# A change to a kernel

A Trainium2 kernel in Tile for eight cores. Each change is traced through the code before it is run; then its result is given, and at the end why.

## The inputs

From the reference program:

~~~python
kernel_name = 'mk_flamingo_gated_d1_seqx_r8_158b79'
~~~

The reference program's inputs, by name, type and shape, before any split over the cores:

~~~text
x: bfloat16 [4, 256, 256]
ctx_512: bfloat16 [4, 256, 64]
g_xattn: bfloat16 [1]
g_ffn: bfloat16 [1]
L0_xattn_W_k: bfloat16 [64, 64]
L0_xattn_b_k: bfloat16 [64]
L0_xattn_ln_gamma: bfloat16 [256]
L0_xattn_ln_beta: bfloat16 [256]
L0_ffn_gate_weight: bfloat16 [16, 256]
L0_ffn_e_score_correction_bias: bfloat16 [16]
L0_ffn_gate_w: bfloat16 [16, 128, 256]
L0_ffn_up_w: bfloat16 [16, 128, 256]
L0_ffn_down_w: bfloat16 [16, 256, 128]
L0_ffn_sh_gate_w: bfloat16 [256, 256]
L0_ffn_sh_up_w: bfloat16 [256, 256]
L0_ffn_sh_down_w: bfloat16 [256, 256]
~~~

## The kernel

This version passes the check below.

~~~python
from concourse import mybir
from concourse.libnrt import PhysicalAddress, get_dma_mask_from_physical, logical_to_physical_core_id
FP32 = mybir.dt.float32
BF16 = mybir.dt.bfloat16
ALU = mybir.AluOpType
ACTF = mybir.ActivationFunctionType
AX = mybir.AxisListType
CORES = ("core_a", "core_b", "hbm")
BIG = 1e30
PAD = -3e38
def input_shard_spec():
    return {
        "x": (("core_a", "core_b"), "hbm", None),
        "ctx_512": (("core_a", "core_b"), None, None),
        "L0_ffn_gate_w": (CORES, None, None),
        "L0_ffn_up_w": (CORES, None, None),
        "L0_ffn_down_w": (CORES, None, None),
        "L0_ffn_sh_gate_w": (("core_b", "hbm"), "core_a"),
        "L0_ffn_sh_up_w": (("core_b", "hbm"), "core_a"),
        "L0_ffn_sh_down_w": (("core_b", "hbm"), "core_a"),
    }
def kernel(tc, ins, outs):
    nc = tc.nc
    out = outs[0].rearrange("b (c p) f -> p (b c) f", p=128)
    with (
        tc.sbuf_pool(name="sb", bufs=1) as sb,
        tc.psum_pool(name="psa", bufs=2) as psa,
        tc.psum_pool(name="psb", bufs=4) as psb,
        tc.psum_pool(name="pso", bufs=1) as pso,
        tc.manual_schedule(),
    ):
        build(tc, nc, ins, out, sb, psa, psb, pso)
def build(tc, nc, ins, out, sb, psa, psb, pso):
    v, s, g, pe, sy = nc.vector, nc.scalar, nc.gpsimd, nc.tensor, nc.sync
    groups = [list(range(8))]
    def T(shape, dt, name):
        return sb.tile(shape, dt, name=name)
    def PA(shape, dt, name):
        return psa.tile(shape, dt, name=name, tag="a")
    def PB(shape, dt, name):
        return psb.tile(shape, dt, name=name, tag="b")
    ctx_sb = T([128, 2, 64], BF16, "ctx_sb")
    x_sb = T([128, 256], BF16, "x_sb")
    wk_sb = T([64, 64], BF16, "wk_sb")
    wsh_in = T([64, 3, 128], BF16, "wsh_in")
    wg_in = T([128, 2, 256], BF16, "wg_in")
    wu_in = T([128, 2, 256], BF16, "wu_in")
    wd_in = T([128, 2, 2, 128], BF16, "wd_in")
    gam = T([64, 256], BF16, "gam")
    bet = T([128, 256], BF16, "bet")
    g2 = T([128, 2], BF16, "g2")
    gw_in = T([16, 256], BF16, "gw_in")
    bias = T([128, 16], BF16, "bias")
    sy.dma_start(out=ctx_sb[:], in_=ins["ctx_512"][0].rearrange("(c p) d -> p c d", p=128))
    sy.dma_start(out=x_sb[:], in_=ins["x"][0])
    g.dma_start(out=wk_sb[:], in_=ins["L0_xattn_W_k"][:, :])
    sy.dma_start(out=wg_in[:], in_=ins["L0_ffn_gate_w"].rearrange("n f h -> f n h"))
    sy.dma_start(out=wu_in[:], in_=ins["L0_ffn_up_w"].rearrange("n f h -> f n h"))
    sy.dma_start(out=wd_in[:], in_=ins["L0_ffn_down_w"].rearrange("n (c p) f -> p n c f", p=128))
    sy.dma_start(out=g2[:, 0:1], in_=ins["g_xattn"][:].partition_broadcast(128))
    sy.dma_start(out=g2[:, 1:2], in_=ins["g_ffn"][:].partition_broadcast(128))
    sy.dma_start(out=bet[:], in_=ins["L0_xattn_ln_beta"][:].partition_broadcast(128))
    sy.dma_start(out=gw_in[:], in_=ins["L0_ffn_gate_weight"][:, :])
    sy.dma_start(out=bias[:], in_=ins["L0_ffn_e_score_correction_bias"][:].partition_broadcast(128))
    s.preload_act_table_set("natural_log_exp_and_others")
    ident = T([128, 128], BF16, "ident")
    ones = T([128, 256], BF16, "ones")
    nmn = T([128, 128], BF16, "nmn")
    mhalf = T([128, 1], FP32, "mhalf")
    near = T([128, 3, 256], BF16, "near")
    far = T([128, 4, 256], BF16, "far")
    gpad = T([128, 10], FP32, "gpad")
    gtop = T([128, 16], FP32, "gtop")
    spad = T([128, 20], FP32, "spad")
    stop = T([128, 16], FP32, "stop")
    v.memset(ident[:], 0.0)
    v.memset(nmn[:], -1.0 / 256)
    v.memset(near[:], 0.0)
    v.memset(far[:], 0.0)
    v.memset(ones[:], 1.0)
    v.memset(mhalf[:], -0.5)
    for t in (gpad, gtop, spad, stop):
        v.memset(t[:], PAD)
    g.affine_select(out=ident[:], in_=ident[:], compare_op=ALU.not_equal, fill=1.0,
                    base=0, pattern=[[-1, 128]], channel_multiplier=1)
    g.dma_start(out=gam[:], in_=ins["L0_xattn_ln_gamma"][:].partition_broadcast(64))
    def load_shared(t):
        name = ("gate", "up", "down")[t]
        g.dma_start(out=wsh_in[:, t, :], in_=ins["L0_ffn_sh_%s_w" % name][:, :])
    load_shared(0)
    load_shared(1)
    ag = [T([128, 8, 256], BF16, "ag%d" % n) for n in range(2)]
    au = [T([128, 8, 256], BF16, "au%d" % n) for n in range(2)]
    ad = [T([128, 8, 256], BF16, "ad%d" % n) for n in range(2)]
    ash = T([128, 3, 8, 64], BF16, "ash")
    pat = "R p f -> S p R f"
    with tc.collective(replica_groups=groups, sems=8,
                       shared_outs=[ag[0][:], ag[1][:], au[0][:], au[1][:], ad[0][:], ad[1][:], ash[:], near[:], far[:]]) as cc1:
        def send(k, dst, src, p=pat):
            cc1.remote_dma_broadcast_einops(dst, src, remote_sem=cc1.sems[k], repeat=p)
        load_shared(2)
        pout = [pso.tile([128, 256], FP32, name="pout%d" % h) for h in range(2)]
        def warm(n):
            for _ in range(n):
                pe.matmul(pout[0][:], ident[:], ones[:], start=True, stop=True)
        pnm = PB([64, 1], FP32, "pnm")
        for c in range(2):
            pe.matmul(pnm[:], ctx_sb[:, c, :], nmn[:, 0:1], start=(c == 0), stop=(c == 1))
        nm = T([64, 1], FP32, "nm")
        v.tensor_copy(nm[:], pnm[:])
        pcT = PB([64, 2, 128], BF16, "pcT")
        for c in range(2):
            pe.transpose(pcT[:, c, :], ctx_sb[:, c, :], ident[:])
        pcc = PB([128, 64], FP32, "pcc")
        for c in range(2):
            pe.matmul(pcc[:], nmn[:], ctx_sb[:, c, :], start=(c == 0), stop=(c == 1))
        cc = T([128, 2, 64], BF16, "cc")
        v.tensor_tensor(cc[:], ctx_sb[:], pcc[:].unsqueeze(1).broadcast_to([128, 2, 64]), ALU.add)
        pA = PA([64, 64], FP32, "pA")
        pe.matmul(pA[:], wk_sb[:], wk_sb[:], start=True, stop=True)
        pxT = PB([128, 2, 128], BF16, "pxT")
        for c in range(2):
            pe.transpose(pxT[:, c, :], x_sb[:, c * 128:(c + 1) * 128], ident[:])
        ccT = T([64, 256], BF16, "ccT")
        s.activation(ccT[:], pcT[:].rearrange("p a b -> p (a b)"), ACTF.Identity, bias=nm[:])
        A = T([64, 64], BF16, "A")
        v.tensor_copy(A[:], pA[:])
        xT = T([128, 2, 128], BF16, "xT")
        v.tensor_copy(xT[:], pxT[:])
        mg = [T([128, 2, 128], BF16, "mg%d" % n) for n in range(2)]
        mu = [T([128, 2, 128], BF16, "mu%d" % n) for n in range(2)]
        pg0 = PA([128, 2, 128], BF16, "pg0")
        for c in range(2):
            pe.transpose(pg0[:, c, :], wg_in[:, 0, c * 128:(c + 1) * 128], ident[:])
        s.copy(mg[0][:], pg0[:])
        send(0, ag[0][:], mg[0][:].rearrange("p a b -> p (a b)"))
        st1 = T([128, 6], FP32, "st1")
        mv1 = T([128, 2], FP32, "mv1")
        cvar = T([128, 1], FP32, "cvar")
        v.bn_stats(st1[:], x_sb[:])
        pD = PB([64, 256], FP32, "pD")
        pe.matmul(pD[:], A[:], ccT[:], start=True, stop=True)
        pT1 = PB([64, 128], FP32, "pT1")
        for c in range(2):
            pe.matmul(pT1[:], cc[:, c, :], xT[:, c, :], start=(c == 0), stop=(c == 1))
        pu0 = PA([128, 2, 128], BF16, "pu0")
        for c in range(2):
            pe.transpose(pu0[:, c, :], wu_in[:, 0, c * 128:(c + 1) * 128], ident[:])
        T1 = T([64, 128], BF16, "T1")
        D = T([64, 256], BF16, "D")
        Dg = T([64, 256], BF16, "Dg")
        s.copy(D[:], pD[:])
        v.bn_aggr(mv1[:], st1[:])
        v.tensor_copy(T1[:], pT1[:])
        v.tensor_scalar(cvar[:], mv1[:, 1:2], 1e-5, 256e-6, ALU.add, ALU.mult)
        v.tensor_tensor(Dg[:], D[:], gam[:], ALU.mult)
        v.tensor_copy(mu[0][:], pu0[:])
        send(0, au[0][:], mu[0][:].rearrange("p a b -> p (a b)"))
        gwT = T([128, 2, 16], BF16, "gwT")
        psim = PB([128, 256], FP32, "psim")
        pe.matmul(psim[:], T1[:], D[:], start=True, stop=True)
        warm(0)
        psg = PB([128, 256], FP32, "psg")
        pe.matmul(psg[:], T1[:], Dg[:], start=True, stop=True)
        pgw = PA([128, 2, 16], BF16, "pgw")
        for c in range(2):
            pe.transpose(pgw[:, c, :], gw_in[:, c * 128:(c + 1) * 128], ident[0:16, 0:16])
        pg1 = PA([128, 4, 128], BF16, "pg1")
        for t, src in enumerate((wg_in, wu_in)):
            for c in range(2):
                pe.transpose(pg1[:, 2 * t + c, :], src[:, 1, c * 128:(c + 1) * 128], ident[:])
        tg = T([128, 2], FP32, "tg")
        eg = T([128, 2], FP32, "eg")
        junk = T([128, 256], BF16, "junk")
        ssq = T([128, 4], FP32, "ssq")
        s.activation(eg[:], g2[:], ACTF.Exp, scale=2.0)
        s.activation(junk[:], psim[:], ACTF.Square, accum_out=ssq[:, 0:1])
        s.activation(ssq[:, 1:2], ssq[:, 0:1], ACTF.Ln, bias=cvar[:], scale=1.0 / 256)
        s.activation(ssq[:, 2:3], ssq[:, 1:2], ACTF.Exp, scale=-0.5)
        s.mul(gwT[:], pgw[:], 0.5)
        s.copy(mg[1][:], pg1[:, 0:2, :])
        s.copy(mu[1][:], pg1[:, 2:4, :])
        warm(2)
        plx = PB([128, 2, 16], FP32, "plx")
        for c in range(2):
            pe.matmul(plx[:, 0, :], xT[:, c, :], gwT[:, c, :], start=(c == 0), stop=(c == 1))
        for c in range(2):
            pe.matmul(plx[:, 1, :], ones[:, 0:128], gwT[:, c, :], start=(c == 0), stop=(c == 1))
        md = T([128, 2, 256], BF16, "md")
        pd = PB([128, 2, 256], BF16, "pd")
        for n in range(2):
            for c in range(2):
                pe.transpose(pd[:, n, c * 128:(c + 1) * 128], wd_in[:, n, c, :], ident[:])
        msf = T([128, 1], FP32, "msf")
        xm = T([128, 256], BF16, "xm")
        k0 = T([128, 2], FP32, "k0")
        gs = T([128, 16], FP32, "gs")
        s.copy(gs[:], plx[:, 1, :])
        v.tensor_scalar(eg[:], eg[:], 1.0, None, ALU.add)
        v.tensor_scalar(k0[:, 0:1], mv1[:, 1:2], 1e-5, None, ALU.add)
        v.reciprocal(tg[:], eg[:])
        v.tensor_scalar(tg[:], tg[:], -2.0, 1.0, ALU.mult, ALU.add)
        tga = tg[:, 0:1]
        v.scalar_tensor_tensor(msf[:], tga, 1.0 / 256, mv1[:, 0:1], ALU.mult, ALU.add)
        g.tensor_scalar(xm[:], x_sb[:], msf[:], None, ALU.subtract)
        send(1, ag[1][:], mg[1][:].rearrange("p a b -> p (a b)"))
        send(7, au[1][:], mu[1][:].rearrange("p a b -> p (a b)"))
        tgs = T([128, 2], FP32, "tgs")
        nl0 = T([128, 2, 16], FP32, "nl0")
        v.tensor_scalar(tgs[:, 0:1], tga, 1.0 / 16, None, ALU.mult)
        v.tensor_tensor(k0[:, 1:2], tga, tga, ALU.mult)
        v.tensor_scalar(tgs[:, 1:2], tga, 1.0 / 128, None, ALU.mult)
        v.scalar_tensor_tensor(k0[:, 0:1], k0[:, 1:2], 1.0 / 65536, k0[:, 0:1], ALU.mult, ALU.add)
        y = T([128, 256], FP32, "y")
        v.scalar_tensor_tensor(y[:], psg[:], ssq[:, 2:3], bet[:], ALU.mult, ALU.add)
        nmax = T([128, 1], FP32, "nmax")
        v.tensor_reduce(nmax[:], y[:], AX.X, ALU.max, negate=True)
        e = T([128, 256], BF16, "e")
        esum = T([128, 1], FP32, "esum")
        s.activation(e[:], y[:], ACTF.Exp, bias=nmax[:], accum_out=esum[:])
        warm(3)
        v.scalar_tensor_tensor(nl0[:, 0, :], gs[:], msf[:], plx[:, 0, :], ALU.mult, ALU.subtract)
        dgt = T([128, 128], BF16, "dgt")
        v.tensor_scalar(dgt[:], ident[:], tga, None, ALU.mult)
        v.tensor_copy(md[:], pd[:])
        junk2 = T([128, 256], BF16, "junk2")
        junk3 = T([128, 256], BF16, "junk3")
        see = T([128, 5], FP32, "see")
        s.activation(junk2[:], e[:], ACTF.Square, scale=tgs[:, 0:1], accum_out=see[:, 0:1])
        s.preload_act_table_set("silu_and_others")
        dgS = T([128, 128], BF16, "dgS")
        g.tensor_scalar(dgS[:], ident[:], esum[:], None, ALU.mult)
        v.scalar_tensor_tensor(junk3[:], e[:], tgs[:, 1:2], xm[:], ALU.mult, ALU.mult, accum_out=see[:, 1:2])
        g.tensor_scalar(nl0[:, 1, :], nl0[:, 0, :], esum[:], None, ALU.mult)
        peT = PB([128, 2, 128], BF16, "peT")
        px2 = [PA([128, 128], FP32, "px2a"), PB([128, 128], FP32, "px2b")]
        for c in range(2):
            pe.matmul(px2[c][:], e[:, c * 128:(c + 1) * 128], dgt[:], start=True, stop=False)
        for c in range(2):
            pe.transpose(peT[:, c, :], e[:, c * 128:(c + 1) * 128], ident[:])
        warm(1)
        for c in range(2):
            pe.matmul(px2[c][:], xm[:, c * 128:(c + 1) * 128], dgS[:], start=False, stop=True)
        eT = T([128, 2, 128], BF16, "eT")
        v.scalar_tensor_tensor(see[:, 3:4], esum[:], k0[:, 0:1], see[:, 1:2], ALU.mult, ALU.add)
        v.tensor_copy(eT[:], peT[:])
        v.scalar_tensor_tensor(see[:, 4:5], see[:, 3:4], esum[:], see[:, 0:1], ALU.mult, ALU.add)
        r = T([128, 1], FP32, "r")
        g.tensor_tensor(r[:], see[:, 4:5], mhalf[:], ALU.pow)
        hT = [T([128, 128], BF16, "hT%d" % c) for c in range(2)]
        for c in range(2):
            v.tensor_copy(hT[c][:], px2[c][:])
        pe_l = PB([128, 16], FP32, "pe_l")
        for c in range(2):
            pe.matmul(pe_l[:], eT[:, c, :], gwT[:, c, :], start=(c == 0), stop=(c == 1))
        warm(0)
        msh = T([128, 3, 64], BF16, "msh")
        psh = PA([128, 3, 64], BF16, "psh")
        for t in range(3):
            pe.transpose(psh[:, t, :], wsh_in[:, t, :], ident[0:64, 0:64])
        lx = T([128, 16], FP32, "lx")
        v.scalar_tensor_tensor(lx[:], pe_l[:], tga, nl0[:, 1, :], ALU.mult, ALU.subtract)
        rs = T([128, 2], FP32, "rs")
        v.reciprocal(rs[:, 0:1], esum[:])
        b2 = T([128, 16], FP32, "b2")
        v.tensor_scalar(b2[:], bias[:], 2.0, 1.0, ALU.mult, ALU.add)
        v.tensor_tensor(rs[:, 1:2], rs[:, 0:1], tga, ALU.mult)
        v.tensor_copy(msh[:], psh[:])
        send(3, ash[:], msh[:], "R p t k -> S p t R k")
        send(2, ad[0][:], md[:, 0, :])
        send(4, ad[1][:], md[:, 1, :])
        th = T([128, 16], FP32, "th")
        s.activation(th[:], lx[:], ACTF.Tanh, scale=r[:])
        shv = ash[:].rearrange("p t (c q) k -> p t c (q k)", c=2)
        guv = [[t[n][:].rearrange("p r (k f) -> p r k f", k=2) for t in (ag, au)] for n in range(2)]
        v.tensor_tensor(spad[:, 0:16], th[:], b2[:], ALU.add)
        sv = spad[:, 0:16].rearrange("p (g k) -> p g k", g=4)
        pairs = T([128, 4, 6], FP32, "pairs")
        v.tensor_tensor(pairs[:, :, 0:4].rearrange("p g (a b) -> p g a b", a=2),
                        sv[:, :, 0:2].unsqueeze(3).broadcast_to([128, 4, 2, 2]),
                        sv[:, :, 2:4].unsqueeze(2).broadcast_to([128, 4, 2, 2]), ALU.add)
        v.tensor_tensor(pairs[:, :, 4:6], sv[:, :, 0:4:2], sv[:, :, 1:4:2], ALU.add)
        v.tensor_scalar(th[:], th[:], 1.0, None, ALU.add)
        v.tensor_reduce(gpad[:, 0:4], pairs[:], AX.X, ALU.max)
        x2 = T([128, 256], FP32, "x2")
        for k, n, ts in ((0, 32, (ag[0], au[0])), (1, 16, (ag[1],)), (7, 16, (au[1],)), (2, 16, (ad[0],)),
                         (3, 16, (ash,)), (4, 16, (ad[1],))):
            cc1.wait_inc(cc1.sems[k], n, acquire=[t[:] for t in ts])
        v.max(gtop[:, 6:14], gpad[:])
        v.match_replace(gpad[:], gtop[:, 0:8], gpad[:], BIG)
        v.scalar_tensor_tensor(sv, gpad[:, 0:4].unsqueeze(2).broadcast_to([128, 4, 4]), BIG, sv,
                               ALU.subtract, ALU.add)
        v.max(stop[:, 4:12], spad[:])
        v.match_replace(spad[:], stop[:, 0:8], spad[:], BIG)
        wr = T([128, 16], BF16, "wr")
        wun = T([128, 16], FP32, "wun")
        wsum = T([128, 2], FP32, "wsum")
        v.scalar_tensor_tensor(wr[:], spad[:, 0:16], BIG, th[:], ALU.is_ge, ALU.mult)
        v.scalar_tensor_tensor(wun[:], spad[:, 0:16], BIG, th[:], ALU.is_ge, ALU.mult, accum_out=wsum[:, 0:1])
        order = [(n, q) for n in range(2) for q in range(2)]
        def column(k, i):
            n, q = order[k]
            return 2 * (4 * q + i) + n
        def spread(k):
            c = column(k, 0)
            return wr[:, c:c + 7:2].unsqueeze(2).broadcast_to([128, 4, 128])
        sls = [T([128, 4, 128], BF16, "sl%d" % k) for k in range(4)]
        acts = [T([128, 4, 128], BF16, "act%d" % k) for k in range(4)]
        ats = [T([128, 4, 128], BF16, "actT%d" % k) for k in range(4)]
        tmp = {k: T([128, 4, 128], BF16, "tmp%d" % k) for k in (0, 2, 3)}
        slsh = T([128, 256], BF16, "slsh")
        acs = T([128, 256], BF16, "acs")
        asT = T([128, 2, 128], BF16, "asT")
        mine = [T([128, 128], BF16, "mine%d" % h) for h in range(2)]
        pus = []
        def multiply(k, t, pool, name):
            n, q = order[k]
            pt = pool([128, 4, 128], FP32, name)
            for c in range(2):
                pe.matmul(pt[:], hT[c][:], guv[n][t][:, 4 * q:4 * q + 4, c, :], start=(c == 0), stop=(c == 1))
            return pt
        def gate(k):
            pt = multiply(k, 0, PA, "pgate")
            s.activation(sls[k][:], pt[:], ACTF.Silu, scale=r[:])
        def up(k):
            pus.append(multiply(k, 1, PB, "pup"))
        def flip(k, left):
            pt = [PA([128, 2, 128], BF16, "pactT"), PB([128, 2, 128], BF16, "pactTb")]
            for i in range(4):
                pe.transpose(pt[i // 2][:, i % 2, :], acts[k][:, i, :], ident[:])
            for i, copy in enumerate((left, s.copy)):
                copy(ats[k][:, 2 * i:2 * i + 2, :], pt[i][:])
        def down(k, part=range(4), halves=range(2)):
            n, q = order[k]
            for i, h in [(i, h) for i in part for h in halves]:
                pe.matmul(pout[h][:, 0:128], ats[k][:, i, :], ad[n][:, 4 * q + i, h * 128:(h + 1) * 128],
                          start=(k == 0 and i == 0), stop=False)
        def weigh(k, count=4):
            for i in range(count):
                c = column(k, i)
                v.scalar_tensor_tensor(acts[k][:, i, :], pus[k][:, i, :], wun[:, c:c + 1], sls[k][:, i, :],
                                       ALU.mult, ALU.mult)
        us = {}
        def up_copy(k):
            us[k] = T([128, 4, 128], BF16, "u%d" % k)
            s.copy(us[k][:], pus[k][:])
        gate(0)
        up(0)
        up_copy(0)
        g.tensor_tensor(tmp[0][:], sls[0][:], us[0][:], ALU.mult)
        gate(1)
        up(1)
        gate(2)
        gate(3)
        up(2)
        up_copy(2)
        up(3)
        for k in (2, 3):
            g.tensor_tensor(tmp[k][:], sls[k][:], spread(k), ALU.mult)
        g.tensor_scalar(x2[:], e[:], rs[:, 1:2], None, ALU.mult)
        g.tensor_tensor(x2[:], x2[:], x_sb[:], ALU.add)
        for i in range(4):
            c = column(0, i)
            v.tensor_scalar(acts[0][:, i, :], tmp[0][:, i, :], wun[:, c:c + 1], None, ALU.mult)
        flip(0, s.copy)
        psgu = PB([128, 2, 256], FP32, "psgu")
        for t in range(2):
            for c in range(2):
                pe.matmul(psgu[:, t, :], hT[c][:], shv[:, t, c, :], start=(c == 0), stop=(c == 1))
        s.activation(slsh[:], psgu[:, 0, :], ACTF.Silu, scale=r[:])
        weigh(1)
        down(0, (0, 1))
        v.tensor_scalar(wsum[:, 0:1], wsum[:, 0:1], 2e-20, 0.4, ALU.add, ALU.mult)
        v.tensor_tensor(acts[2][:], tmp[2][:], us[2][:], ALU.mult)
        flip(1, v.tensor_copy)
        down(0, (2, 3))
        pt2 = PA([128, 4, 128], BF16, "pactT2")
        for i in range(4):
            pe.transpose(pt2[:, i, :], acts[2][:, i, :], ident[:])
        s.copy(ats[2][:], pt2[:])
        v.tensor_tensor(acts[3][:], tmp[3][:], pus[3][:], ALU.mult)
        down(1)
        v.scalar_tensor_tensor(acs[:], psgu[:, 1, :], wsum[:, 0:1], slsh[:], ALU.mult, ALU.mult)
        flip(3, v.tensor_copy)
        down(2, halves=(0,))
        pst = PA([128, 2, 128], BF16, "pst")
        for i in range(2):
            pe.transpose(pst[:, i, :], acs[:, i * 128:(i + 1) * 128], ident[:])
        down(2, halves=(1,))
        v.tensor_copy(asT[:], pst[:])
        v.reciprocal(wsum[:, 1:2], wsum[:, 0:1])
        tgr = T([128, 2], FP32, "tgr")
        v.tensor_tensor(tgr[:, 0:1], tg[:, 1:2], r[:], ALU.mult)
        v.tensor_tensor(tgr[:, 1:2], wsum[:, 1:2], tgr[:, 0:1], ALU.mult)
        for h in range(2):
            down(3, halves=(h,))
            for i in range(2):
                pe.matmul(pout[h][:, 0:128], asT[:, i, :], shv[:, 2, i, h * 128:(h + 1) * 128],
                          start=False, stop=(i == 1))
        for h in range(2):
            v.scalar_tensor_tensor(mine[h][:], pout[h][:, 0:128], tgr[:, 1:2], x2[:, h * 128:(h + 1) * 128],
                                   ALU.mult, ALU.add)
        for h in range(2):
            sy.dma_start(out=out[:, 0, h * 128:(h + 1) * 128], in_=mine[h][:])
        for arm in tc.SwitchCoreId([mybir.EngineType.Pool]):
            rank = arm.logical % 8
            phys = [logical_to_physical_core_id(arm.logical - rank + r, arm.node_id_4, trn_type="TRN2") for r in range(8)]
            masks = [get_dma_mask_from_physical(phys[r], phys[0]) for r in range(8)]
            if rank:
                pa = PhysicalAddress.from_phys(phys[0])
                to = near[:, rank - 1, :] if rank < 4 else far[:, rank - 4, :]
                for h in range(2):
                    cc1.remote_dma(to[:, h * 128:(h + 1) * 128], mine[h][:], remote_sem=cc1.sems[5 + rank // 4],
                                   pid=pa.pnc, routing_id=pa.rid, dma_engine_mask=masks[rank])
            else:
                cnt = [2 * sum(bin(m).count("1") for m in ms) for ms in (masks[1:4], masks[4:])]
                cc1.wait_inc(cc1.sems[5], cnt[0], acquire=[near[:]])
                cc1.wait_inc(cc1.sems[6], cnt[1], acquire=[far[:]])
    sy.dma_start(out=out[:, 1:4, :], in_=near[:])
    sy.dma_start(out=out[:, 4:8, :], in_=far[:])
~~~

## The check

Each version is built for the chip and then run in the instruction-level simulator with its race detector on. The run must end, and the outputs must be finite and agree with the reference within bounds. A version can fail by a data race, a semaphore race, a deadlock, NaN or inf, wrong values, a read of memory that it has not written, or a refusal by the build. The simulator fills memory that was never written with NaN and refuses most reads of bytes that still belong to an earlier tile. Tile gives a tile its slot at its first write; tiles of one tag take their slots in the order in which the code first writes them, while other ready work may be reordered; a deadlock over slots is found when the kernel is built. The race detector takes semaphore waits and drains, with what follows from them, as order. Queue order serves between TensorE's matmuls and transposes, except in the row-tile case below; on another engine it does not order a compute instruction's write after an earlier compute instruction's read, whatever the distance. It also counts as data races, when nothing orders them, two engines on one PSUM bank and 32-partition quadrant, reads included; two matmuls from different row tiles of one tiling mode into one bank and quadrant; and two Pool instructions in which different Q7 cores both read or both write the same 16 partitions, the cores being counted from each operand's start partition. A wait on an engine's compute instruction covers its earlier compute instructions. Most reads of SBUF or PSUM bytes last written under another tensor's name are refused, padding included.

## Change 1, to the kernel above

~~~diff
--- before.py
+++ after.py
@@ -98,6 +98,9 @@
                        shared_outs=[ag[0][:], ag[1][:], au[0][:], au[1][:], ad[0][:], ad[1][:], ash[:], near[:], far[:]]) as cc1:
         def send(k, dst, src, p=pat):
             cc1.remote_dma_broadcast_einops(dst, src, remote_sem=cc1.sems[k], repeat=p)
+        def await_sends(*sends):
+            for k, n, ts in sends:
+                cc1.wait_inc(cc1.sems[k], n, acquire=[t[:] for t in ts])
         load_shared(2)
         pout = [pso.tile([128, 256], FP32, name="pout%d" % h) for h in range(2)]
         def warm(n):
@@ -226,10 +229,10 @@
         junk2 = T([128, 256], BF16, "junk2")
         junk3 = T([128, 256], BF16, "junk3")
         see = T([128, 5], FP32, "see")
+        dgS = T([128, 128], BF16, "dgS")
+        s.mul(dgS[:], ident[:], esum[:])
         s.activation(junk2[:], e[:], ACTF.Square, scale=tgs[:, 0:1], accum_out=see[:, 0:1])
         s.preload_act_table_set("silu_and_others")
-        dgS = T([128, 128], BF16, "dgS")
-        g.tensor_scalar(dgS[:], ident[:], esum[:], None, ALU.mult)
         v.scalar_tensor_tensor(junk3[:], e[:], tgs[:, 1:2], xm[:], ALU.mult, ALU.mult, accum_out=see[:, 1:2])
         g.tensor_scalar(nl0[:, 1, :], nl0[:, 0, :], esum[:], None, ALU.mult)
         peT = PB([128, 2, 128], BF16, "peT")
@@ -242,22 +245,43 @@
         for c in range(2):
             pe.matmul(px2[c][:], xm[:, c * 128:(c + 1) * 128], dgS[:], start=False, stop=True)
         eT = T([128, 2, 128], BF16, "eT")
+        hT = [T([128, 128], BF16, "hT%d" % c) for c in range(2)]
         v.scalar_tensor_tensor(see[:, 3:4], esum[:], k0[:, 0:1], see[:, 1:2], ALU.mult, ALU.add)
-        v.tensor_copy(eT[:], peT[:])
+        v.tensor_copy(hT[0][:], px2[0][:])
         v.scalar_tensor_tensor(see[:, 4:5], see[:, 3:4], esum[:], see[:, 0:1], ALU.mult, ALU.add)
         r = T([128, 1], FP32, "r")
         g.tensor_tensor(r[:], see[:, 4:5], mhalf[:], ALU.pow)
-        hT = [T([128, 128], BF16, "hT%d" % c) for c in range(2)]
-        for c in range(2):
-            v.tensor_copy(hT[c][:], px2[c][:])
-        pe_l = PB([128, 16], FP32, "pe_l")
-        for c in range(2):
-            pe.matmul(pe_l[:], eT[:, c, :], gwT[:, c, :], start=(c == 0), stop=(c == 1))
-        warm(0)
+        v.tensor_copy(eT[:], peT[:])
+        v.tensor_copy(hT[1][:], px2[1][:])
         msh = T([128, 3, 64], BF16, "msh")
-        psh = PA([128, 3, 64], BF16, "psh")
+        psh = PB([128, 3, 64], BF16, "psh")
         for t in range(3):
             pe.transpose(psh[:, t, :], wsh_in[:, t, :], ident[0:64, 0:64])
+        await_sends((0, 32, (ag[0], au[0])), (1, 16, (ag[1],)), (7, 16, (au[1],)))
+        guv = [[t[n][:].rearrange("p r (k f) -> p r k f", k=2) for t in (ag, au)] for n in range(2)]
+        order = [(n, q) for n in range(2) for q in range(2)]
+        pus, pgs = {}, {}
+        def project(dst, name, pool, t, k, cs=range(2)):
+            n, q = order[k]
+            if k not in dst:
+                dst[k] = pool([128, 4, 128], FP32, name)
+            for c in cs:
+                pe.matmul(dst[k][:], hT[c][:], guv[n][t][:, 4 * q:4 * q + 4, c, :], start=(c == 0), stop=(c == 1))
+        def gate(k, cs=range(2)):
+            project(pgs, "pgate", PA, 0, k, cs)
+        def up(k, cs=range(2)):
+            project(pus, "pup", PB, 1, k, cs)
+        pe_l = PB([128, 16], FP32, "pe_l")
+        gate(0, (0,))
+        up(0, (0,))
+        for c in range(2):
+            pe.matmul(pe_l[:], eT[:, c, :], gwT[:, c, :], start=(c == 0), stop=(c == 1))
+        gate(1, (0,))
+        for k in range(2):
+            gate(k, (1,))
+            if k == 0:
+                up(0, (1,))
+        up(1)
         lx = T([128, 16], FP32, "lx")
         v.scalar_tensor_tensor(lx[:], pe_l[:], tga, nl0[:, 1, :], ALU.mult, ALU.subtract)
         rs = T([128, 2], FP32, "rs")
@@ -272,7 +296,6 @@
         th = T([128, 16], FP32, "th")
         s.activation(th[:], lx[:], ACTF.Tanh, scale=r[:])
         shv = ash[:].rearrange("p t (c q) k -> p t c (q k)", c=2)
-        guv = [[t[n][:].rearrange("p r (k f) -> p r k f", k=2) for t in (ag, au)] for n in range(2)]
         v.tensor_tensor(spad[:, 0:16], th[:], b2[:], ALU.add)
         sv = spad[:, 0:16].rearrange("p (g k) -> p g k", g=4)
         pairs = T([128, 4, 6], FP32, "pairs")
@@ -283,9 +306,7 @@
         v.tensor_scalar(th[:], th[:], 1.0, None, ALU.add)
         v.tensor_reduce(gpad[:, 0:4], pairs[:], AX.X, ALU.max)
         x2 = T([128, 256], FP32, "x2")
-        for k, n, ts in ((0, 32, (ag[0], au[0])), (1, 16, (ag[1],)), (7, 16, (au[1],)), (2, 16, (ad[0],)),
-                         (3, 16, (ash,)), (4, 16, (ad[1],))):
-            cc1.wait_inc(cc1.sems[k], n, acquire=[t[:] for t in ts])
+        await_sends((2, 16, (ad[0],)), (3, 16, (ash,)), (4, 16, (ad[1],)))
         v.max(gtop[:, 6:14], gpad[:])
         v.match_replace(gpad[:], gtop[:, 0:8], gpad[:], BIG)
         v.scalar_tensor_tensor(sv, gpad[:, 0:4].unsqueeze(2).broadcast_to([128, 4, 4]), BIG, sv,
@@ -297,7 +318,6 @@
         wsum = T([128, 2], FP32, "wsum")
         v.scalar_tensor_tensor(wr[:], spad[:, 0:16], BIG, th[:], ALU.is_ge, ALU.mult)
         v.scalar_tensor_tensor(wun[:], spad[:, 0:16], BIG, th[:], ALU.is_ge, ALU.mult, accum_out=wsum[:, 0:1])
-        order = [(n, q) for n in range(2) for q in range(2)]
         def column(k, i):
             n, q = order[k]
             return 2 * (4 * q + i) + n
@@ -312,31 +332,20 @@
         acs = T([128, 256], BF16, "acs")
         asT = T([128, 2, 128], BF16, "asT")
         mine = [T([128, 128], BF16, "mine%d" % h) for h in range(2)]
-        pus = []
-        def multiply(k, t, pool, name):
-            n, q = order[k]
-            pt = pool([128, 4, 128], FP32, name)
-            for c in range(2):
-                pe.matmul(pt[:], hT[c][:], guv[n][t][:, 4 * q:4 * q + 4, c, :], start=(c == 0), stop=(c == 1))
-            return pt
-        def gate(k):
-            pt = multiply(k, 0, PA, "pgate")
-            s.activation(sls[k][:], pt[:], ACTF.Silu, scale=r[:])
-        def up(k):
-            pus.append(multiply(k, 1, PB, "pup"))
-        def flip(k, left):
-            pt = [PA([128, 2, 128], BF16, "pactT"), PB([128, 2, 128], BF16, "pactTb")]
-            for i in range(4):
-                pe.transpose(pt[i // 2][:, i % 2, :], acts[k][:, i, :], ident[:])
-            for i, copy in enumerate((left, s.copy)):
-                copy(ats[k][:, 2 * i:2 * i + 2, :], pt[i][:])
+        def silu(k):
+            s.activation(sls[k][:], pgs[k][:], ACTF.Silu, scale=r[:])
+        def flip(k, a, pool, copy, n=2):
+            pt = pool([128, n, 128], BF16, "pactT")
+            for i in range(n):
+                pe.transpose(pt[:, i, :], acts[k][:, a + i, :], ident[:])
+            copy(ats[k][:, a:a + n, :], pt[:])
         def down(k, part=range(4), halves=range(2)):
             n, q = order[k]
             for i, h in [(i, h) for i in part for h in halves]:
                 pe.matmul(pout[h][:, 0:128], ats[k][:, i, :], ad[n][:, 4 * q + i, h * 128:(h + 1) * 128],
                           start=(k == 0 and i == 0), stop=False)
-        def weigh(k, count=4):
-            for i in range(count):
+        def weigh(k, part=range(4)):
+            for i in part:
                 c = column(k, i)
                 v.scalar_tensor_tensor(acts[k][:, i, :], pus[k][:, i, :], wun[:, c:c + 1], sls[k][:, i, :],
                                        ALU.mult, ALU.mult)
@@ -344,46 +353,46 @@
         def up_copy(k):
             us[k] = T([128, 4, 128], BF16, "u%d" % k)
             s.copy(us[k][:], pus[k][:])
-        gate(0)
-        up(0)
+        silu(0)
         up_copy(0)
         g.tensor_tensor(tmp[0][:], sls[0][:], us[0][:], ALU.mult)
-        gate(1)
-        up(1)
+        silu(1)
         gate(2)
+        up(2)
+        silu(2)
         gate(3)
-        up(2)
+        silu(3)
         up_copy(2)
         up(3)
         for k in (2, 3):
             g.tensor_tensor(tmp[k][:], sls[k][:], spread(k), ALU.mult)
         g.tensor_scalar(x2[:], e[:], rs[:, 1:2], None, ALU.mult)
         g.tensor_tensor(x2[:], x2[:], x_sb[:], ALU.add)
-        for i in range(4):
-            c = column(0, i)
-            v.tensor_scalar(acts[0][:, i, :], tmp[0][:, i, :], wun[:, c:c + 1], None, ALU.mult)
-        flip(0, s.copy)
         psgu = PB([128, 2, 256], FP32, "psgu")
         for t in range(2):
             for c in range(2):
                 pe.matmul(psgu[:, t, :], hT[c][:], shv[:, t, c, :], start=(c == 0), stop=(c == 1))
+        for i in range(4):
+            c = column(0, i)
+            v.tensor_scalar(acts[0][:, i, :], tmp[0][:, i, :], wun[:, c:c + 1], None, ALU.mult)
+        flip(0, 0, PA, s.copy)
+        flip(0, 2, PA, s.copy)
+        weigh(1, (0, 1))
+        flip(1, 0, PA, s.copy)
         s.activation(slsh[:], psgu[:, 0, :], ACTF.Silu, scale=r[:])
-        weigh(1)
-        down(0, (0, 1))
+        down(0)
+        weigh(1, (2, 3))
         v.tensor_scalar(wsum[:, 0:1], wsum[:, 0:1], 2e-20, 0.4, ALU.add, ALU.mult)
+        flip(1, 2, PA, s.copy)
         v.tensor_tensor(acts[2][:], tmp[2][:], us[2][:], ALU.mult)
-        flip(1, v.tensor_copy)
-        down(0, (2, 3))
-        pt2 = PA([128, 4, 128], BF16, "pactT2")
-        for i in range(4):
-            pe.transpose(pt2[:, i, :], acts[2][:, i, :], ident[:])
-        s.copy(ats[2][:], pt2[:])
+        flip(2, 0, PB, s.copy, 4)
         v.tensor_tensor(acts[3][:], tmp[3][:], pus[3][:], ALU.mult)
         down(1)
         v.scalar_tensor_tensor(acs[:], psgu[:, 1, :], wsum[:, 0:1], slsh[:], ALU.mult, ALU.mult)
-        flip(3, v.tensor_copy)
+        flip(3, 0, PA, v.tensor_copy)
+        flip(3, 2, PA, s.copy)
         down(2, halves=(0,))
-        pst = PA([128, 2, 128], BF16, "pst")
+        pst = PB([128, 2, 128], BF16, "pst")
         for i in range(2):
             pe.transpose(pst[:, i, :], acs[:, i * 128:(i + 1) * 128], ident[:])
         down(2, halves=(1,))
~~~

### Trace

**Step 1, the hunks in order.**
- Hunk 1 adds `await_sends`, a wrapper over `cc1.wait_inc`.
- Hunk 2 moves `dgS` from Pool to `s.mul(dgS[:], ident[:], esum[:])`, ahead of `junk2` and the silu table preload.
- Hunk 3 reorders the copies to `hT[0]`, `see[:, 4:5]`, `r`, `eT`, `hT[1]`. It moves `psh` from tag "a" to tag "b", moves the waits on sems 0, 1 and 7 ahead of sends 3, 2 and 4, and issues gate 0, gate 1, up 0 and up 1 around `pe_l`.
- Hunks 4 to 6 remove the old `guv` and `order`, and keep only the waits on sems 2, 4 and 3 at the old place.
- Hunk 7 replaces `multiply`, `gate` and `flip` with `silu`, a one-tile `flip` and `weigh` by parts.
- Hunk 8 reorders the expert tail. Tile "pactT2" becomes a "pactT" on tag "b", and `pst` moves to tag "b".

**Step 2, `dgS` on ScalarE.** Is the operand legal? `esum` is [128,1] FP32 in SBUF. The Trainium skill says ACTIVATE takes scale as a per-partition pointer, and `scale=r[:]` is used that way in this file. That `s.mul` accepts an access pattern as its factor is not visible in the printed lines; the instruction beneath it is legal.

Copy-like functions sit in every table set, so standing before the preload does no harm. `esum` comes from the accumulator of the previous ACT instruction on `e`. The skill warns that such an operand is read stale without a semaphore. Tile tracks that read after write and inserts the wait. The reader, `pe.matmul(px2[c][:], xm..., dgS[:], start=False...)`, comes later in the code.

**Step 3, waits moved before sends 3, 2 and 4.** Can the cores wait on each other for ever? The order on each core is send(0) for `ag[0]`, send(0) for `au[0]`, send(1), send(7), then `r`, then the waits 0:32, 1:16, 7:16. The four sends need `mg` and `mu`, which come from transposes of local weights and copies that stand before any wait. No core needs a peer's send 2, 3 or 4 to pass these waits.

If the waits hold the Pool queue, sends 3, 2 and 4 leave later, and the waits on 2, 3 and 4 stand after them. `r` on Pool precedes the waits, so `th` and `silu` do not hang on anything behind them. The cycle does not exist.

Semaphore counts: sem 0 gets two sends of 16, giving 32; sems 1, 7, 2, 3 and 4 get one send each. Every semaphore is waited on once at its full count, as before, so no other increment can meet a wait. Sems 5 and 6 are untouched.

**Step 4, reads of the gathered weights.** Who writes `ag` and `au` before `project` reads them? The acquire lists name `ag[0], au[0]`, `ag[1]` and `au[1]`, and `await_sends(...)` is emitted before `guv` and the first `gate(0, (0,))`. `ash` and `ad` are read first by `psgu` and `down(0)`, both after the second `await_sends`. Every read has its acquire ahead of it.

**Step 5, split accumulation groups.** Could one group's start clear another's bits? The PE order is gate0 c0, up0 c0, pe_l c0 and c1, gate1 c0, gate0 c1, up0 c1, gate1 c1, up1 c0 and c1. Each of pgate0, pgate1, pup0 and pup1 is [128,4,128] FP32 = 2048 bytes, a full bank, and `pe_l` has its own. `start` clears one bank only, so the open groups keep their bits. Each bank gets c=0 with start and c=1 with stop, once each. `if k not in dst` keeps one tile per k.

**Step 6, tag "a", two slots.** First writes in order: pA, pg0, pu0, pgw, pg1, px2a, pgate0, pgate1, pgate2, pgate3, then pactT for 0/0, 0/2, 1/0, 1/2, 3/0, 3/2.
- pgate0 needs pg1 free, which is the `mg[1]` and `mu[1]` copies.
- pgate1 needs px2a free, which is the `hT[0]` copy.
- pgate2 needs silu(0), which needs `r` and pgate0's c=1, earlier on PE.
- pgate3 needs silu(1).
- flip 0/0 and 0/2 need silu(2) and silu(3).
- flip 1/0 needs the ACT copy of 0/0.

ACT order is Tanh, silu0, copy u0, silu1, silu2, silu3, copy u2. silu2 waits for gate2, which waits only for silu0. No cycle here.

**Step 7, tag "b", four slots.** First writes from plx: plx, pd, px2b, peT, psh, pup0, pe_l, pup1, pup2, pup3, psgu, the expert 2 pactT, pst. `pe_l = PB(...)` is called before `up(0, (0,))`, but the slot goes at first write, so pup0 is ahead.
- psh takes plx's slot after `gs` and `nl0[:, 0, :]`.
- pup0 takes pd's after `md`.
- pe_l takes peT's after `eT`; that copy needs only earlier PE work.
- pup1 takes px2b's after `hT[1]`.
- pup2 takes pe_l's after `lx`, which needs only pe_l.
- pup3 takes psh's after `msh`, which on VectorE stands behind `lx`.
- psgu takes pup0's after `up_copy(0)`.
- The expert 2 tile takes pup1's after `weigh(1, (2, 3))`, emitted before it.
- pst takes pup2's after `up_copy(2)`.

All releases come from earlier work, so the chain unwinds.

**Step 8, bank conflicts.** Do two engines meet on a bank? pgs is read by ACT only; pus[0] and pus[2] by ACT; pus[1] and pus[3] by VectorE. psgu half 0 is read by ACT and half 1 by VectorE, but `acs` takes `slsh` as input, so the reads are ordered. Each pactT has one reader, and Tile serialises pairs of engines within a tile. psh transposes use 64 rows in a bank whose previous reader was VectorE on plx, with the release between them and the older matmuls.

**Step 9, the tail's data.** `weigh(1, (0, 1))` writes `acts[1][:, 0:2]` before flip(1,0), and (2,3) before flip(1,2). `ats[0]` is filled by two copies before `down(0)`; `ats[1]` before `down(1)`; `ats[2]` by one four-wide copy before `down(2)`; `ats[3]` by two before `down(3)`. `down(0)` now runs whole; start falls on i=0 for each h, in separate pout banks. `wun` precedes every `weigh`. `wsum[:, 0:1]` is scaled before `acs`.

**Step 10, names.** `pus` and `pgs` are dictionaries, and all indices 0 to 3 are filled before use: `gate(2)` precedes silu(2), `gate(3)` precedes silu(3). `order` and `guv` now stand above their users. The file already repeats tile names such as "pgate".

**Step 11, weighing.** No fault was found. The riskiest new access is the early PE read of `ag` and `au`, closed by `await_sends((0, 32, (ag[0], au[0])), (1, 16, (ag[1],)), (7, 16, (au[1],)))`. What remains is the access-pattern factor in `s.mul` and slot order in tag "b". The forecast is a pass.

Verdict before the run: it passes the check (chance of passing: 84 in 100).

### Result

The version passed the check.

## Why change 1 passed

A near version failed with a data race:

~~~text
concourse.bass_interp.WorkerRaceCondition: Worker process crashed during simulation: 1 (exit code 1), 4 (exit code 1), 5 (exit code 1), 6 (exit code 1), 7 (exit code 1), 8 (exit code 1)
Worker 1 raised bass_rust.RaceCondition: Multi-core race on ag0_158: prior op issued by core 0, current op issued by core 0 (detected on core 0)
READ(ag0_158) without proper synchronization with prior op WRITE(ag0_158) that updates collective_0_88 to 2, but this READ only waited on collective_0_88 >= 0.
[cut]
~~~

From that version to this one:

~~~diff
--- before.py
+++ after.py
@@ -99,4 +99,7 @@
         def send(k, dst, src, p=pat):
             cc1.remote_dma_broadcast_einops(dst, src, remote_sem=cc1.sems[k], repeat=p)
+        def await_sends(*sends):
+            for k, n, ts in sends:
+                cc1.wait_inc(cc1.sems[k], n, acquire=[t[:] for t in ts])
         load_shared(2)
         pout = [pso.tile([128, 256], FP32, name="pout%d" % h) for h in range(2)]
@@ -255,4 +258,5 @@
         for t in range(3):
             pe.transpose(psh[:, t, :], wsh_in[:, t, :], ident[0:64, 0:64])
+        await_sends((0, 32, (ag[0], au[0])), (1, 16, (ag[1],)), (7, 16, (au[1],)))
         guv = [[t[n][:].rearrange("p r (k f) -> p r k f", k=2) for t in (ag, au)] for n in range(2)]
         order = [(n, q) for n in range(2) for q in range(2)]
@@ -303,7 +307,5 @@
         v.tensor_reduce(gpad[:, 0:4], pairs[:], AX.X, ALU.max)
         x2 = T([128, 256], FP32, "x2")
-        for k, n, ts in ((0, 32, (ag[0], au[0])), (1, 16, (ag[1],)), (7, 16, (au[1],)), (2, 16, (ad[0],)),
-                         (3, 16, (ash,)), (4, 16, (ad[1],))):
-            cc1.wait_inc(cc1.sems[k], n, acquire=[t[:] for t in ts])
+        await_sends((2, 16, (ad[0],)), (3, 16, (ash,)), (4, 16, (ad[1],)))
         v.max(gtop[:, 6:14], gpad[:])
         v.match_replace(gpad[:], gtop[:, 0:8], gpad[:], BIG)
~~~

The change moves the first expert matmuls ahead of routing: `gate(0, (0,))` and `up(0, (0,))` now read `ag[0]` and `au[0]` before `lx` is formed. Those bytes are pushed in by all eight cores, so this is where it could most easily have broken. The line that keeps it right is `await_sends((0, 32, (ag[0], au[0])), (1, 16, (ag[1],)), (7, 16, (au[1],)))`, printed before `guv` and the first `project`.

The deciding rule is the settled tool fact that `wait_inc` by default only declares a coming count, and that later accesses of the `acquire` buffers wait for it, earlier ones not. A declaration printed after the reads therefore protects none of them.

The near version shows this. It kept the single loop over all six semaphores after `v.tensor_reduce(gpad[:, 0:4], pairs[:], AX.X, ALU.max)`, below the early matmuls. Its message reports a READ of `ag0_158` that "only waited on collective_0_88 >= 0", against a WRITE that updates it to 2, which is one sender's increment. The read is likely the first `gate(0, (0,))` matmul. Counts are whole: eight senders times 2 is 16 per broadcast, and sem 0 carries two broadcasts, 32. `ad` and `ash` are first read after the second `await_sends`.

On a chip. No chip run of this version is shown, and a pass in the simulator leaves that open.

The trace in hindsight. The forecast was right. Step 4 decided it: each acquire stands ahead of the first read of its buffer.

Two phrases are too narrow. Step 6 says that gate2 "waits only for silu0"; `order[2]` is (1, 0), so gate2 also reads `ag[1]` and waits for sem 1. Step 7 says that `lx` "needs only pe_l"; it also reads `nl0[:, 1, :]`, which Pool writes earlier. Neither closes a cycle. Step 3 argued conditionally, "If the waits hold the Pool queue, sends 3, 2 and 4 leave later"; by default `wait_inc` executes nothing and itself holds no engine, and the conclusion that no cycle exists stands.

Recounted: sem 0 gets 32 and sems 1, 7, 2, 3 and 4 get 16 each; pgate and pup tiles are 4 × 128 × 4 = 2048 bytes, one bank.

Step 2 left open whether `s.mul` takes `esum[:]` as factor, since the builder is not printed; the pass settles that it builds. The pass also shows that the slots of tag "b", which step 7 traced, do not deadlock.

To carry over. When reads of a buffer filled by remote sends move earlier, check that the `wait_inc` naming that buffer in `acquire` is printed before the first moved read, with a count that covers every send into that buffer, and that any increment of that semaphore which it does not count is ordered after the wait or after the increments that it counts.
